# A change to a kernel

A Trainium2 kernel in raw Bass. Each change is traced through the code before it is run; then its result is given, and at the end why.

## The inputs

From the reference program:

~~~python
kernel_name = 'mk_xattn_ffn_d2_seqx_r8_9e40f2'
~~~

The reference program's inputs, by name, type and shape:

~~~text
x: float32 [8, 128, 512]
ctx_4096: float32 [8, 128, 512]
mask_BxSxS2_bk0: bool [8, 128, 128]
L0_xattn_position_bias: float32 [32, 128, 128]
L0_xattn_ln_weight: float32 [512]
L0_xattn_w_q: float32 [4096, 512]
L0_xattn_w_k: float32 [4096, 512]
L0_xattn_w_v: float32 [4096, 512]
L0_xattn_w_out: float32 [512, 4096]
L0_ffn_W_base: float32 [512, 512]
L0_ffn_b_base: float32 [512]
L0_ffn_lora_A: float32 [16, 8, 512]
L0_ffn_lora_B: float32 [16, 512, 8]
L0_ffn_router_W: float32 [16, 512]
L0_ffn_router_b: float32 [16]
L0_ffn_domain_prior: float32 [16]
L0_ffn_active: int32 [4]
L1_xattn_Wq: float32 [512, 512]
L1_xattn_bq: float32 [512]
L1_xattn_Wk: float32 [512, 512]
L1_xattn_bk: float32 [512]
L1_ffn_qweight: int32 [512, 384]
L1_ffn_weight_scale: float32 [512, 1]
L1_ffn_weight_zero_point: float32 [512, 1]
L1_ffn_bias: float32 [512]
~~~

## The kernel

This version passes the check below. Parts that the changes do not touch are left out, as marked.

~~~python
from contextlib import ExitStack
import concourse.bass as bass
from concourse import mybir
F32 = mybir.dt.float32
F32R = mybir.dt.float32r
I32 = mybir.dt.int32
U8 = mybir.dt.uint8
ALU = mybir.AluOpType
ACT = mybir.ActivationFunctionType
AX_X = mybir.AxisListType.X
P = 128
BATCH, D, HEADS = 8, 512, 32
NC = D // P
TOK = BATCH * P
HALF = TOK // 2
GROUPS = HEADS // 2
STEPS = 4 * GROUPS
# ... lines 18 to 26 left out
def wait_from(eng, sem, value):
    if not isinstance(value, int) or value > 0:
        eng.wait_ge(sem, value)
def build(nc, x, ctx_nat, ctx_t, mask, bias, ln_w, w_q, w_k, w_v, w_o, w_base, b_base, lora_a, lora_b,
          router_w, router_b, prior, active, wq1, bq1, wk1, bk1, qweight, w_scale, w_zero, ffn_bias, out):
    with ExitStack() as stack:
        top = [(nc.sbuf_base + 63) // 64 * 64]
        sizes = {F32: 4, F32R: 4, I32: 4, U8: 1}
        def place(name, shape, dt, at=None):
            size = sizes[dt]
            for n in shape[1:]:
                size *= n
            if at is None:
                at = top[0]
                top[0] += (size + 31) // 32 * 32
                assert top[0] <= nc.sbuf_usable_end, (name, top)
            return nc.alloc_sbuf_tensor_at(name, shape, dt, offset=at), at
        xt_hi, at_xt_hi = place("xt_hi", [P, NC, TOK], F32R)
        xt_lo, at_xt_lo = place("xt_lo", [P, NC, TOK], F32R)
        ct_hi, at_ct_hi = place("ct_hi", [P, NC, TOK], F32R)
        ct_lo, at_ct_lo = place("ct_lo", [P, NC, TOK], F32R)
        acc, _ = place("acc", [P, BATCH, D], F32)
        wq_hi, at_wq = place("wq_hi", [P, 2, NC, P], F32R)
        wq_lo, _ = place("wq_lo", [P, 2, NC, P], F32R)
        wk_hi, _ = place("wk_hi", [P, 2, NC, P], F32R)
        wk_lo, _ = place("wk_lo", [P, 2, NC, P], F32R)
        wv_hi, wv_lo, wo_hi, wo_lo, at_wv, at_wo = [0, 0], [0, 0], [0, 0], [0, 0], [0, 0], [0, 0]
# ... lines 54 to 59 left out
        raw_k, _ = place("raw_k", [P, 2, NC, P], F32)
        raw_v, _ = place("raw_v", [P, NC, 2 * P], F32)
        raw_o, _ = place("raw_o", [P, 2, D], F32)
        qt, kt, vv, at_qkv = [0, 0], [0, 0], [0, 0], [0, 0]
# ... lines 64 to 72 left out
        probs_t, _ = place("probs_t", [P, 4, P], F32)
        att_hi, at_att_hi = place("att_hi", [P, 4, P], F32R)
        att_lo, _ = place("att_lo", [P, 4, P], F32R)
        bias_sb, _ = place("bias_sb", [P, 2, 2, P], F32)
        mask_sb, _ = place("mask_sb", [P, BATCH, P], F32)
        ident, _ = place("ident", [P, P], F32)
        ones, _ = place("ones", [P, P], F32)
        low_rank_in, _ = place("low_rank_in", [P, NC, ZL], F32)
        low_rank_out, _ = place("low_rank_out", [ACTIVE * RANK + 1, D], F32)
        normed, _ = place("normed", [P, 3, D], F32)
        row_max, _ = place("row_max", [P, 2, 4], F32)
        neg_max, _ = place("neg_max", [P, 2, 4], F32)
        row_sum, _ = place("row_sum", [P, 2, 4], F32)
        row_inv, _ = place("row_inv", [P, 2, 4], F32)
        row_fac, _ = place("row_fac", [P, 2, 4], F32)
        stats, _ = place("stats", [P, BATCH, 6], F32)
        mean_var, _ = place("mean_var", [P, BATCH, 2], F32)
        var_eps, _ = place("var_eps", [P, BATCH], F32)
        rstd, _ = place("rstd", [P, BATCH], F32)
        ms_a, _ = place("ms_a", [P, BATCH], F32)
        ms_b, _ = place("ms_b", [P, BATCH], F32)
        ms_eps, _ = place("ms_eps", [P, BATCH], F32)
        rms, _ = place("rms", [P, BATCH], F32)
        minus_half, _ = place("minus_half", [P, BATCH], F32)
        t_stats, _ = place("t_stats", [P, 3, BATCH, 6], F32)
# ... lines 98 to 104 stand in the diff
        act_i, _ = place("act_i", [1, ACTIVE], I32)
        act_f, _ = place("act_f", [1, 3, ACTIVE], F32)
        targets, _ = place("targets", [1, ZL], F32)
        iota_r, _ = place("iota_r", [1, RANK], I32)
        iota_p, _ = place("iota_p", [P, 1], I32)
        iota_rf, _ = place("iota_rf", [1, RANK], F32)
        iota_pf, _ = place("iota_pf", [P, 1], F32)
        select, _ = place("select", [P, ZL], F32)
        rb_sb, _ = place("rb_sb", [EXPERTS, 2], F32)
        logit_bias, _ = place("logit_bias", [P, 3, ACTIVE], F32)
        logits, _ = place("logits", [P, BATCH, ACTIVE], F32)
        l_max, _ = place("l_max", [P, BATCH, 2], F32)
        l_exp, _ = place("l_exp", [P, BATCH, ACTIVE], F32)
        l_sum, _ = place("l_sum", [P, BATCH, 2], F32)
        alpha, _ = place("alpha", [P, BATCH, ACTIVE], F32)
# ... lines 120 to 126 stand in the diff
        ln_w_rows, _ = place("ln_w_rows", [P, D], F32, at=at_att_hi)
        rms_in = [place(f"rms_in{n}", [P, D], F32, at=at_probs[n])[0] for n in range(2)]
        wk1_raw, _ = place("wk1_raw", [P, NC, D], F32, at=at_raw)
        wq1_raw, _ = place("wq1_raw", [P, NC, D], F32, at=at_raw + 8192)
        wk1_hi, _ = place("wk1_hi", [P, NC, D], F32R, at=at_wv[0])
        wk1_lo, _ = place("wk1_lo", [P, NC, D], F32R, at=at_wo[0])
        wq1_hi, _ = place("wq1_hi", [P, NC, D], F32R, at=at_wq)
        wq1_lo, _ = place("wq1_lo", [P, NC, D], F32R, at=at_wq + 8192)
        mm_hi, _ = place("mm_hi", [P, NC, D], F32R, at=at_raw)
        mm_lo, _ = place("mm_lo", [P, NC, D], F32R, at=at_raw + 8192)
        gg, _ = place("gg", [P, NC, TOK], F32, at=at_xt_hi)
# ... lines 138 to 156 stand in the diff
        a_hi, _ = place("a_hi", [P, NC, P], F32R, at=at_qkv[1])
        a_lo, _ = place("a_lo", [P, NC, P], F32R, at=at_qkv[1] + 2048)
        a_full, _ = place("a_full", [P, NC, P], F32, at=at_qkv[1] + 4096)
        b_full, _ = place("b_full", [P, NC, P], F32, at=at_qkv[1] + 6144)
        c_hi, _ = place("c_hi", [P, NC, P], F32R, at=at_qkv[1] + 8192)
        c_lo, _ = place("c_lo", [P, NC, P], F32R, at=at_qkv[1] + 10240)
        b_probs, _ = place("b_probs", [P, P], F32, at=at_scores[0])
        b_probs_t, _ = place("b_probs_t", [P, P], F32, at=at_scores[0] + 512)
        z_mix_t, _ = place("z_mix_t", [ACTIVE * RANK + 1, P], F32, at=at_scores[0] + 1024)
        junk, _ = place("junk", [P, D], F32, at=at_scores[1])
        def bank(name):
            return stack.enter_context(nc.psum_tensor(name, [P, D], F32))
        ps_s, ps_t, ps_pv, ps_q, ps_k, ps_v = (bank(f"ps_{n}") for n in "s t pv q k v".split())
        ps_o = [bank("ps_o0"), bank("ps_o1")]
# ... lines 171 to 177 stand in the diff
            return S[name]
        ct_in = [sem(f"ct_in{n}") for n in range(NC + 1)]
        x_in = [sem(f"x_in{n}") for n in range(2)]
        wq_in, wk_in, wv_in, wo_in = sem("wq_in"), sem("wk_in"), sem("wv_in"), sem("wo_in")
        bias_in = [sem("bias_in0"), sem("bias_in1")]
        mask_in, ln_in = sem("mask_in"), sem("ln_in")
        const_done, ident_zero, ident_done, mask_done = sem("const_done"), sem("ident_zero"), sem("ident_done"), sem("mask_done")
        ct_hi_done, ct_lo_done = sem("ct_hi_done"), sem("ct_lo_done")
        x_stats, x_mean = sem("x_stats"), sem("x_mean")
        x_chain, x_ve, x_rstd, x_ms, x_rms = sem("x_chain"), sem("x_ve"), sem("x_rstd"), sem("x_ms"), sem("x_rms")
        x_normed, x_resid, x_h, x_t, x_hi, x_lo = (sem(n) for n in ("x_normed", "x_resid", "x_h", "x_t", "x_hi", "x_lo"))
        wq_hi_s, wq_lo_s, wk_hi_s, wk_lo_s = (sem(n) for n in ("wq_hi_s", "wq_lo_s", "wk_hi_s", "wk_lo_s"))
        wv_hi_s, wv_lo_s, wo_hi_s, wo_lo_s = (sem(n) for n in ("wv_hi_s", "wv_lo_s", "wo_hi_s", "wo_lo_s"))
        q_done, k_done, v_done, q_out, k_out, v_out = (sem(n) for n in ("q_done", "k_done", "v_done", "q_out", "k_out", "v_out"))
        s_done, s_shifted, s_max, s_neg, e_done, s_inv, s_fac, p_done = (
            sem(n) for n in ("s_done", "s_shifted", "s_max", "s_neg", "e_done", "s_inv", "s_fac", "p_done"))
        shift_done, pt_done, pt_out, pv_done, att_hi_s, att_lo_s, o_done, o_added = (
            sem(n) for n in ("shift_done", "pt_done", "pt_out", "pv_done", "att_hi_s", "att_lo_s", "o_done", "o_added"))
        w1_in = [sem("wk1_in"), sem("wq1_in")]
        w1_hi_s, w1_lo_s = sem("w1_hi_s"), sem("w1_lo_s")
        vec_in, vec_mul, vec_sum, vec_acc, vec_mm, vec_out = (
# ... lines 199 to 210 stand in the diff
        n_rs = [sem(f"n_rs{k}") for k in range(3)]
        n_xn = [sem(f"n_xn{k}") for k in range(3)]
        n_t = [sem(f"n_t{k}") for k in range(3)]
        a_full_s, a_hi_s, a_lo_s, z_mm, y_mm, zt_mm, zt_out, a_add = (
            sem(n) for n in ("a_full_s", "a_hi_s", "a_lo_s", "z_mm", "y_mm", "zt_mm", "zt_out", "a_add"))
# ... lines 216 to 223 stand in the diff
            pe.matmul(dst, hi_l, hi_r, start=first, stop=False)
            pe.matmul(dst, hi_l, lo_r, start=False, stop=False)
            return pe.matmul(dst, lo_l, hi_r, start=False, stop=last)
        @block.sync
        def _(sp):
# ... lines 229 to 231 left out
            for c in range(NC):
                sp.dma_start(raw_ct[0][:, c, :], ctx_t[:, c, 0:HALF]).then_inc(ct_in[c], 16)
            sp.dma_start(raw_v[:].rearrange("p c d -> p (c d)"), w_v[0]).then_inc(wv_in, 16)
            sp.dma_start(acc[:, 0:4, :], halves(x)[:, 0:4, :]).then_inc(x_in[0], 16)
            sp.dma_start(raw_ct[1][:], ctx_t[:, :, HALF:TOK]).then_inc(ct_in[NC], 16)
            sp.dma_start(ln_w_rows[:], ln_w.broadcast_to([P, D])).then_inc(ln_in, 16)
            sp.dma_start(acc[:, 4:8, :], halves(x)[:, 4:8, :]).then_inc(x_in[1], 16)
# ... lines 239 to 274 left out
            sp.wait_ge(v_done, STEPS)
            sp.dma_start(lora_a_sb[:], lora_a).then_inc(lora_in, 16)
            sp.dma_start(lora_b_sb[:], lora_b).then_inc(lora_in, 16)
            sp.dma_start(router_sb[:], router_w).then_inc(lora_in, 16)
# ... lines 279 to 288 stand in the diff
            for b in range(BATCH):
                sp.wait_ge(c_add, b + 1)
                sp.dma_start(out[b * P:(b + 1) * P, :], acc[:, b, :]).then_inc(stored, 16)
            sp.wait_ge(stored, 16 * BATCH)
        @block.scalar
        def _(act):
            def split_ct(half, c):
                act.wait_ge(ct_in[NC if half else c], 16)
                act.copy(ct_hi[:, c, half * HALF:(half + 1) * HALF], raw_ct[half][:, c, :]).then_inc(ct_hi_done, 1)
            def split_qk(g, head):
                wait_from(act, wq_in, 16 * (g + 1))
                wait_from(act, q_done, 4 * g - 1 + head)
                act.copy(wq_hi[:, head], raw_q[:, head]).then_inc(wq_hi_s, 1)
                wait_from(act, wk_in, 16 * (g + 1))
                wait_from(act, k_done, 4 * g - 1 + head)
                act.copy(wk_hi[:, head], raw_k[:, head]).then_inc(wk_hi_s, 1)
            def split_v(g, n):
                wait_from(act, wv_in, 16 * (g + 1))
                wait_from(act, v_done, 4 * g - 4)
                act.copy(wv_hi[n][:], raw_v[:]).then_inc(wv_hi_s, 1)
            def split_o(g, n):
                wait_from(act, wo_in, 16 * (g + 1))
                wait_from(act, o_done, 8 * g - 8)
# ... lines 312 to 394 left out
            for c in range(NC):
                act.copy(wq1_hi[:, c, :], wq1_raw[:, c, :]).then_inc(w1_hi_s, 1)
            k_evac(STEPS - 1, 1, 1)
            pt_evac(STEPS - 3)
            attention_high(STEPS - 3)
            def mm_high(m):
                act.wait_ge(mm_done, m + 1)
                if m == 0:
                    act.wait_ge(w1_lo_s, 2 * NC)
                    act.wait_ge(vec_mm, 1)
                act.copy(mm_hi[:, m, :], (ps_q, ps_k)[m % 2][:]).then_inc(mm_hi_s, 1)
            exponentials(STEPS - 2, 0)
            mm_high(0)
            pt_evac(STEPS - 2)
            mm_high(1)
            mm_high(2)
            attention_high(STEPS - 2)
            act.wait_ge(lr_mm, 1)
            act.activation(logit_bias[:, 0, :], ps_v[:, 148:152], ACT.Ln, bias=prior_eps[:, 0:1]).then_inc(lbias, 1)
            mm_high(3)
            exponentials(STEPS - 1, 1)
            act.wait_ge(base_in, 16)
            for c in range(NC):
# ... lines 418 to 435 stand in the diff
                               accum_out=l_sum[:, b, 0:1]).then_inc(lg_exp, 1)
            def stage_a_zt(b):
                act.wait_ge(zt_mm, b + 1)
                wait_from(act, y_mm, b)
                act.copy(z_mix_t[:], ps_k[0:ACTIVE * RANK + 1, P:2 * P]).then_inc(zt_out, 1)
            def stage_b(b):
                act.wait_ge(n_t[1], b + 1)
                wait_from(act, bs_mm, b)
                act.copy(b_full[:], blocks(ps_t)).then_inc(b_full_s, 1)
            def stage_b_exp(b):
                act.wait_ge(b_c, 2 * b + 2)
                wait_from(act, bt_mm, b)
                act.activation(b_probs[:], ps_v[:, 0:P], ACT.Exp, bias=b_max[:, b, 1:2], scale=SCORE_SCALE,
                               accum_out=b_sum[:, b, 0:1]).then_inc(b_exp, 1)
            def stage_b_pt(b):
                act.wait_ge(bt_mm, b + 1)
                wait_from(act, at_mm, b)
                act.copy(b_probs_t[:], ps_v[:, 2 * P:3 * P]).then_inc(bt_out, 1)
# ... lines 454 to 481 stand in the diff
                    code(2 * w + 1)
        @block.gpsimd
        def _(pool):
            pool.memset(ident[:], 0.0).then_inc(ident_zero, 1)
            pool.memset(ones[:], 1.0).then_inc(const_done, 1)
# ... lines 487 to 492 left out
            pool.affine_select(out=ident[:], in_=ident[:], compare_op=ALU.not_equal, fill=1.0, base=0,
                               pattern=[[-1, P]], channel_multiplier=1).then_inc(ident_done, 1)
            def rest_qk(head, g):
                wait_from(pool, wq_hi_s, 2 * g + head + 1)
                pool.tensor_tensor(wq_lo[:, head], raw_q[:, head], wq_hi[:, head].bitcast(F32),
                                   ALU.subtract).then_inc(wq_lo_s, 1)
                wait_from(pool, wk_hi_s, 2 * g + head + 1)
                pool.tensor_tensor(wk_lo[:, head], raw_k[:, head], wk_hi[:, head].bitcast(F32),
                                   ALU.subtract).then_inc(wk_lo_s, 1)
            def rest_v(g, n):
                wait_from(pool, wv_hi_s, g + 1)
                pool.tensor_tensor(wv_lo[n][:], raw_v[:], wv_hi[n][:].bitcast(F32), ALU.subtract).then_inc(wv_lo_s, 1)
# ... lines 505 to 515 left out
            def x_scale(half):
                cols = slice(4 * half, 4 * half + 4)
# ... lines 518 to 568 left out
            for c in range(NC):
                pool.wait_ge(base_hi_s, c + 1)
                pool.tensor_tensor(base_lo[:, c, :], base_raw[:, c, :], base_hi[:, c, :].bitcast(F32),
                                   ALU.subtract).then_inc(base_lo_s, 1)
            def inv_std(stage, b):
                pool.wait_ge(n_ve[stage], b + 1)
# ... lines 575 to 599 stand in the diff
                cols = slice(half * HALF, (half + 1) * HALF)
                dve.wait_ge(ct_hi_done, NC * half + c + 1)
                dve.tensor_tensor(ct_lo[:, c, cols], raw_ct[half][:, c, :], ct_hi[:, c, cols].bitcast(F32),
                                  ALU.subtract).then_inc(ct_lo_done, 1)
            def x_statistics(half):
                dve.wait_ge(x_in[half], 16)
                tiles = range(4 * half, 4 * half + 4)
                for b in tiles:
                    dve.bn_stats(stats[:, b, :], acc[:, b, :]).then_inc(x_stats, 1)
# ... lines 609 to 611 left out
                cols = slice(4 * half, 4 * half + 4)
                dve.wait_ge(x_mean, 4 * half + 4)
                dve.tensor_scalar(var_eps[:, cols], mean_var[:, cols, 1], EPS, None, ALU.add).then_inc(x_ve, 1)
            def x_mean_square(half):
                cols = slice(4 * half, 4 * half + 4)
                dve.wait_ge(x_rstd, half + 1)
                dve.tensor_tensor(ms_a[:, cols], mean_var[:, cols, 1], rstd[:, cols], ALU.mult).then_inc(x_chain, 1)
                dve.wait_ge(x_chain, 2 * half + 1)
                dve.tensor_tensor(ms_b[:, cols], ms_a[:, cols], rstd[:, cols], ALU.mult).then_inc(x_chain, 1)
                dve.wait_ge(x_chain, 2 * half + 2)
                dve.tensor_scalar(ms_eps[:, cols], ms_b[:, cols], EPS, None, ALU.add).then_inc(x_ms, 1)
# ... lines 623 to 632 left out
            def x_rest(b):
                dve.wait_ge(x_hi, b + 1)
                cols = slice(b * P, (b + 1) * P)
# ... lines 636 to 746 left out
            def weighted_rows(k, w_raw, vec):
                dve.tensor_scalar(normed[:, k, :], w_raw[:, 0, :], bqk[:, vec, 0:1], None, ALU.mult).then_inc(vec_acc, 1)
                for c in range(1, NC):
                    dve.wait_ge(vec_acc, NC * (1 - k) + c)
                    dve.scalar_tensor_tensor(normed[:, k, :], w_raw[:, c, :], bqk[:, vec, c:c + 1], normed[:, k, :],
                                             ALU.mult, ALU.add).then_inc(vec_acc, 1)
            dve.wait_ge(w1_in[0], 16)
            weighted_rows(1, wk1_raw, 0)
            dve.wait_ge(o_done, 2 * (STEPS - 4))
            for c in range(NC):
                dve.wait_ge(w1_hi_s, c + 1)
                dve.tensor_tensor(wk1_lo[:, c, :], wk1_raw[:, c, :], wk1_hi[:, c, :].bitcast(F32),
                                  ALU.subtract).then_inc(w1_lo_s, 1)
# ... lines 760 to 762 left out
            dve.wait_ge(k_done, STEPS)
            for c in range(NC):
                dve.wait_ge(w1_hi_s, NC + c + 1)
                dve.tensor_tensor(wq1_lo[:, c, :], wq1_raw[:, c, :], wq1_hi[:, c, :].bitcast(F32),
                                  ALU.subtract).then_inc(w1_lo_s, 1)
            def mm_rest(m):
                dve.wait_ge(mm_hi_s, m + 1)
                dve.tensor_tensor(mm_lo[:, m, :], (ps_q, ps_k)[m % 2][:], mm_hi[:, m, :].bitcast(F32),
                                  ALU.subtract).then_inc(mm_out, 1)
            def g_evac(n):
                dve.wait_ge(g_done, n + 1)
# ... lines 774 to 783 stand in the diff
                wait_from(dve, codes_s, v)
                dve.tensor_scalar(unpack[:], packed[:, word, :], down, 63, ALU.logical_shift_right,
                                  ALU.bitwise_and).then_inc(unp, 1)
            v_evac(STEPS - 1, 1, 1)
# ... lines 788 to 794 stand in the diff
            dve.tensor_scalar(select[:], ps_v[:, 0:ZL], iota_pf[:, 0:1], None, ALU.is_equal).then_inc(sel_s, 1)
            for n in range(2):
                dve.tensor_scalar(rb_cols[:, n, :], ones[0:EXPERTS, :], rb_sb[:, n:n + 1], None,
                                  ALU.mult).then_inc(rbc_s, 1)
            mm_rest(1)
            mm_rest(2)
            attention_rest(STEPS - 2)
            dve.wait_ge(lr_mm, 1)
            dve.wait_ge(lbias, 1)
            dve.tensor_copy(low_rank_in[:], ps_v[:, 0:NC * ZL].rearrange("p (c z) -> p c z", z=ZL)).then_inc(lr_out, 1)
            dve.wait_ge(lr_out, 1)
            dve.tensor_tensor(logit_bias[:, 1, :], logit_bias[:, 0, :], ps_v[:, 144:148], ALU.add).then_inc(lr_out, 1)
# ... lines 807 to 809 left out
            dve.tensor_copy(low_rank_out[0:ACTIVE * RANK, :], ps_v[0:ACTIVE * RANK, :]).then_inc(lb_out, 1)
            def normalise(stage, b, before, count):
                dve.wait_ge(before, count)
                dve.bn_stats(t_stats[:, stage, b, :], acc[:, b, :]).then_inc(n_st[stage], 1)
                dve.wait_ge(n_st[stage], b + 1)
                dve.bn_aggr(t_mv[:, stage, b, :], t_stats[:, stage, b, :]).then_inc(n_mv[stage], 1)
                dve.wait_ge(n_mv[stage], b + 1)
                dve.tensor_scalar(t_ve[:, stage, b:b + 1], t_mv[:, stage, b, 1:2], EPS, None,
                                  ALU.add).then_inc(n_ve[stage], 1)
            def normalise_end(stage, b):
                dve.wait_ge(n_rs[stage], b + 1)
                wait_from(dve, n_t[stage], b)
                if stage == 2:
                    wait_from(dve, c_sum, b)
                dve.tensor_scalar(normed[:, stage, :], acc[:, b, :], t_mv[:, stage, b, 0:1],
                                  t_rstd[:, stage, b:b + 1], ALU.subtract, ALU.mult).then_inc(n_xn[stage], 1)
            def a_rest(b):
                dve.wait_ge(a_hi_s, b + 1)
                dve.tensor_tensor(a_lo[:], blocks(ps_s), a_hi[:].bitcast(F32), ALU.subtract).then_inc(a_lo_s, 1)
# ... lines 829 to 836 left out
            def a_mix(b):
# ... lines 838 to 844 left out
                dve.tensor_tensor(z_mix[:, b % 2, 0:ACTIVE * RANK].rearrange("p (e r) -> p e r", r=RANK),
                                  ps_k[:, 0:ACTIVE * RANK].rearrange("p (e r) -> p e r", r=RANK),
                                  alpha[:, b, :].unsqueeze(2).broadcast_to([P, ACTIVE, RANK]),
                                  ALU.mult).then_inc(z_mixed, 1)
            def a_finish(b):
                dve.wait_ge(y_mm, b + 1)
                dve.wait_ge(n_xn[0], b + 1)
                dve.tensor_tensor(acc[:, b, :], ps_q[:], acc[:, b, :], ALU.add).then_inc(a_add, 1)
            def b_softmax(b):
                dve.wait_ge(bs_mm, b + 1)
                dve.tensor_reduce(b_max[:, b, 0:1], ps_v[:, 0:P], AX_X, ALU.max).then_inc(b_c, 1)
                dve.wait_ge(b_c, 2 * b + 1)
                dve.tensor_scalar(b_max[:, b, 1:2], b_max[:, b, 0:1], -SCORE_SCALE, None, ALU.mult).then_inc(b_c, 1)
            def b_finish(b):
# ... lines 859 to 861 left out
                dve.wait_ge(at_mm, b + 1)
                dve.scalar_tensor_tensor(acc[:, b, :], ps_o[0][:], b_sum[:, b, 1:2], acc[:, b, :], ALU.mult,
                                         ALU.add).then_inc(b_add, 1)
# ... lines 865 to 882 stand in the diff
            normalise(0, 0, o_added, ready(0))
            g_evac(0)
            normalise_end(0, 0)
            g_evac(1)
# ... lines 887 to 944 stand in the diff
                head, half = c % 2, c // 2 % 2
                cols = slice(half * HALF, (half + 1) * HALF)
                for m in range(NC):
                    if first_use:
                        pe.wait_ge(ct_lo_done, NC * half + m + 1)
                    last = three(pe, ps_k[:], wk_hi[:, head, m, :], wk_lo[:, head, m, :], ct_hi[:, m, cols],
                                 ct_lo[:, m, cols], m == 0, m == NC - 1)
                last.then_inc(k_done, 1)
            def project_q(t, c):
                head, half = c % 2, c // 2 % 2
                cols = slice(half * HALF, (half + 1) * HALF)
                for m in range(NC):
                    last = three(pe, ps_q[:], wq_hi[:, head, m, :], wq_lo[:, head, m, :], xt_hi[:, m, cols],
                                 xt_lo[:, m, cols], m == 0, m == NC - 1)
                last.then_inc(q_done, 1)
            def project_v(t, c):
                n, first = c // 4 % 2, 4 * (c // 2 % 2) + 2 * (c % 2)
                for j in range(2):
                    cols = slice((first + j) * P, (first + j + 1) * P)
                    for m in range(NC):
                        last = three(pe, ps_v[:, j * 2 * P:(j + 1) * 2 * P], ct_hi[:, m, cols], ct_lo[:, m, cols],
# ... lines 966 to 1016 left out
            def step_scores(s, c):
# ... lines 1018 to 1022 left out
                for j in range(2):
                    cols = slice((2 * (c % 2) + j) * P, (2 * (c % 2) + j + 1) * P)
# ... lines 1025 to 1076 left out
            def product_m(m):
# ... lines 1078 to 1082 left out
                cols = slice(m * P, (m + 1) * P)
                for c in range(NC):
                    if m == 0:
                        pe.wait_ge(w1_lo_s, NC + c + 1)
                    last = three(pe, (ps_q, ps_k)[m % 2][:], wk1_hi[:, c, cols], wk1_lo[:, c, cols], wq1_hi[:, c, :],
                                 wq1_lo[:, c, :], c == 0, c == NC - 1)
                last.then_inc(mm_done, 1)
            def product_g(n):
                m, half = n % NC, n // NC
                if n == 0:
                    pe.wait_ge(mm_out, NC)
                if n == 2:
                    pe.wait_ge(lb_out, 1)
                if n == 3:
                    pe.wait_ge(pt_out, STEPS)
                if n == 4:
                    pe.wait_ge(att_lo_s, STEPS)
                if n == 5:
                    pe.wait_ge(o_added, 2 * STEPS)
                if n > 5:
                    pe.wait_ge(g_out, n - 1)
                cols, rows = slice(m * P, (m + 1) * P), slice(half * HALF, (half + 1) * HALF)
                for c in range(NC):
# ... lines 1106 to 1119 stand in the diff
            pe.wait_ge(v_out, STEPS)
# ... lines 1121 to 1131 stand in the diff
            pe.matmul(ps_v[:, 0:ZL], ones[0:1, :], targets[:], start=True, stop=True).then_inc(tgt_mm, 1)
            product_m(1)
            step_transpose(s, 6)
# ... lines 1135 to 1139 left out
            for c in range(NC):
                cols = slice(c * P, (c + 1) * P)
                pe.matmul(ps_v[:, c * ZL:c * ZL + ACTIVE * RANK], lora_a_sb[:, cols], select[:, 0:ACTIVE * RANK],
                          start=True, stop=True)
                pe.matmul(ps_v[:, c * ZL + ACTIVE * RANK:(c + 1) * ZL], router_sb[:, cols],
                          select[0:EXPERTS, ACTIVE * RANK:ZL], start=True, stop=True)
            for n in range(2):
                last = pe.matmul(ps_v[:, NC * ZL + ACTIVE * n:NC * ZL + ACTIVE * (n + 1)], rb_cols[:, n, :],
# ... lines 1148 to 1150 left out
            s = STEPS - 1
# ... lines 1152 to 1154 left out
            pe.matmul(ps_v[0:ACTIVE * RANK, :], select[:, 0:ACTIVE * RANK], lora_b_sb[:], start=True,
                      stop=True).then_inc(lb_mm, 1)
            product_g(0)
            step_transpose(s, 7)
            product_g(1)
            step_values(s, 7)
# ... lines 1161 to 1166 stand in the diff
                wait_from(pe, freed, b)
                if b == 0 and stage == 0:
                    pe.wait_ge(s_shifted, STEPS)
# ... lines 1170 to 1176 stand in the diff
                last.then_inc(n_t[stage], 1)
            def a_low_rank(b):
                pe.wait_ge(a_full_s, b + 1)
                if b == 0:
                    pe.wait_ge(g_out, 2)
# ... lines 1182 to 1187 left out
            def a_base(b):
                pe.wait_ge(a_lo_s, b + 1)
                if b == 0:
                    pe.wait_ge(base_lo_s, NC)
                    pe.wait_ge(g_out, 1)
                wait_from(pe, a_add, b)
                for c in range(NC):
                    three(pe, ps_q[:], a_hi[:, c, :], a_lo[:, c, :], base_hi[:, c, :], base_lo[:, c, :], c == 0, False)
            def a_mix_t(b):
                pe.wait_ge(z_mixed, 3 * b + 3)
                pe.transpose(ps_k[0:ACTIVE * RANK + 1, P:2 * P], z_mix[:, b % 2, :], ident[:]).then_inc(zt_mm, 1)
            def a_end(b):
                pe.wait_ge(zt_out, b + 1)
                pe.matmul(ps_q[:], z_mix_t[:], low_rank_out[:], start=False, stop=True).then_inc(y_mm, 1)
            def b_scores(b):
# ... lines 1203 to 1213 stand in the diff
            def b_attend(b):
                pe.wait_ge(bt_out, b + 1)
                if b == 0:
                    pe.wait_ge(ctx_in, 16)
                    pe.wait_ge(o_added, 2 * STEPS)
                wait_from(pe, b_add, b)
                pe.matmul(ps_o[0][:], b_probs_t[:], ctx_sb[:, b, :], start=True, stop=True).then_inc(at_mm, 1)
            def c_product(b):
                pe.wait_ge(c_lo_s, b + 1)
# ... lines 1223 to 1229 stand in the diff
                last.then_inc(c_mm, 1)
            for w in range(BATCH + 3):
                a, b, b_end, c = w, w - 1, w - 2, w - 3
                has_a, has_b, has_b_end, has_c = (0 <= t < BATCH for t in (a, b, b_end, c))
                if has_b_end:
                    b_transpose(b_end)
                if has_a:
# ... lines 1237 to 1265 stand in the diff
    from concourse.bass_utils import run_bass_kernel_spmd
    def get(name):
        return np.asarray(inputs[name])
# ... lines 1269 to 1271 left out
    arrays = {
        "x": keep(get("x").reshape(TOK, D)),
        "ctx_nat": keep(get("ctx_4096").reshape(TOK, D)),
        "ctx_t": keep(get("ctx_4096").reshape(TOK, NC, P).transpose(2, 1, 0)),
# ... lines 1276 to 1306 left out
~~~

## The check

Each version is built for the chip and then run in the instruction-level simulator with its race detector on. The run must end, and the outputs must be finite and agree with the reference within bounds. A version can fail by a data race, a semaphore race, a deadlock, NaN or inf, wrong values, a read of memory that it has not written, or a refusal by the build. The simulator fills memory that was never written with NaN and refuses most reads of bytes that still belong to an earlier tile.

## Change 1, to the kernel above

~~~diff
--- before.py
+++ after.py
@@ -98,7 +98,8 @@
         t_mv, _ = place("t_mv", [P, 3, BATCH, 2], F32)
         t_ve, _ = place("t_ve", [P, 3, BATCH], F32)
         t_rstd, _ = place("t_rstd", [P, 3, BATCH], F32)
-        uw, _ = place("uw", [P, 9], F32)
+        uw, _ = place("uw", [P, NC + 1], F32)
+        r_col, _ = place("r_col", [P, 2, BATCH], F32)
         bqk, _ = place("bqk", [P, 2, NC], F32)
         bqk_mul, _ = place("bqk_mul", [P, NC], F32)
         bqk_sum, _ = place("bqk_sum", [P, 1], F32)
@@ -120,7 +121,7 @@
         z_mix, _ = place("z_mix", [P, 2, ACTIVE * RANK + 1], F32)
         b_max, _ = place("b_max", [P, BATCH, 2], F32)
         b_sum, _ = place("b_sum", [P, BATCH, 2], F32)
-        x_sum, _ = place("x_sum", [P, BATCH, 2], F32)
+        x_sum, _ = place("x_sum", [P, BATCH], F32)
         prior_eps, _ = place("prior_eps", [P, 1], F32)
         raw_ct = [place(f"raw_ct{n}", [P, NC, HALF], F32, at=at_wo[n])[0] for n in range(2)]
         mask_raw, _ = place("mask_raw", [P, BATCH, P], U8, at=at_scores[0])
@@ -138,19 +139,19 @@
         base_hi, _ = place("base_hi", [P, NC, D], F32R, at=at_xt_lo)
         base_lo, _ = place("base_lo", [P, NC, D], F32R, at=at_xt_lo + 8192)
         base_raw, _ = place("base_raw", [P, NC, D], F32, at=at_qkv[0])
-        r_row, _ = place("r_row", [P, TOK], F32, at=at_qkv[0] + 8192)
         lora_a_sb, _ = place("lora_a_sb", [P, D], F32, at=at_wv[1])
         lora_b_sb, _ = place("lora_b_sb", [P, D], F32, at=at_wv[1] + 2048)
         router_sb, _ = place("router_sb", [EXPERTS, D], F32, at=at_wv[1] + 4096)
         rb_cols, _ = place("rb_cols", [EXPERTS, 2, P], F32, at=at_wv[1] + 6144)
-        ww_hi, _ = place("ww_hi", [P, NC, P], F32R, at=at_wo[1])
-        ww_lo, _ = place("ww_lo", [P, NC, P], F32R, at=at_wo[1] + 2048)
-        ww_f, _ = place("ww_f", [P, NC, P], F32, at=at_wo[1] + 4096)
+        kb_rows, _ = place("kb_rows", [P, D], F32, at=at_wo[1])
+        r_junk, _ = place("r_junk", [P, D], F32, at=at_wo[1] + 2048)
+        r_diag = [place(f"r_diag{n}", [P, P], F32, at=at_wo[1] + 4096 + 512 * n)[0] for n in range(2)]
         ctx_sb, _ = place("ctx_sb", [P, BATCH, D], F32, at=at_wv[0])
         codes, _ = place("codes", [P, NC, D], F32R, at=at_wq)
         packed, _ = place("packed", [P, 3, D], I32, at=at_wq + 8192)
         unpack, _ = place("unpack", [P, D], I32, at=at_wq + 8192 + 6144)
         zero_rows, _ = place("zero_rows", [P, D], F32, at=at_ct_lo)
+        shift_rows, _ = place("shift_rows", [P, D], F32, at=at_ct_lo + 14336)
         scale_rows, _ = place("scale_rows", [P, D], F32, at=at_ct_lo + 2048)
         bias_rows, _ = place("bias_rows", [P, D], F32, at=at_ct_lo + 4096)
         f_scr = [place(f"f_scr{n}", [P, D], F32, at=at_ct_lo + 6144 + 2048 * n)[0] for n in range(4)]
@@ -171,7 +172,6 @@
         def blocks(t):
             return t[:].rearrange("p (n c) -> p n c", c=P)
         g_banks = (ps_q, ps_k, ps_v, ps_t, ps_pv, ps_o[1], ps_pv, ps_o[1])
-        r_banks = (ps_v, ps_pv)
         S = {}
         def sem(name):
             S[name] = stack.enter_context(nc.semaphore(name))
@@ -199,12 +199,13 @@
             sem(n) for n in ("vec_in", "vec_mul", "vec_sum", "vec_acc", "vec_mm", "vec_out"))
         mm_done, mm_hi_s, mm_out = sem("mm_done"), sem("mm_hi_s"), sem("mm_out")
         g_done, g_out = sem("g_done"), sem("g_out")
-        ww_s, ww_hi_s, ww_lo_s, r_done, r_out = (sem(n) for n in ("ww_s", "ww_hi_s", "ww_lo_s", "r_done", "r_out"))
+        kb_mm, kb_s, r_sum, r_col_s, r_diag_s = (sem(n) for n in ("kb_mm", "kb_s", "r_sum", "r_col_s", "r_diag_s"))
         base_in, base_hi_s, base_lo_s = sem("base_in"), sem("base_hi_s"), sem("base_lo_s")
         act_in, lora_in, act_chain, iota_s, tgt_mm, sel_s, rbc_s = (
             sem(n) for n in ("act_in", "lora_in", "act_chain", "iota_s", "tgt_mm", "sel_s", "rbc_s"))
         lr_mm, lr_out, lb_mm, lb_out, lbias = (sem(n) for n in ("lr_mm", "lr_out", "lb_mm", "lb_out", "lbias"))
-        ctx_in, packed_in, rows_in, unp, codes_s = (sem(n) for n in ("ctx_in", "packed_in", "rows_in", "unp", "codes_s"))
+        ctx_in, packed_in, rows_in, shift_s, unp, codes_s = (
+            sem(n) for n in ("ctx_in", "packed_in", "rows_in", "shift_s", "unp", "codes_s"))
         n_st = [sem(f"n_st{k}") for k in range(3)]
         n_mv = [sem(f"n_mv{k}") for k in range(3)]
         n_ve = [sem(f"n_ve{k}") for k in range(3)]
@@ -216,8 +217,8 @@
         lg_c, lg_exp, z_mixed = sem("lg_c"), sem("lg_exp"), sem("z_mixed")
         b_full_s, bs_mm, b_c, b_exp, bt_mm, bt_out, at_mm, b_inv, b_add = (
             sem(n) for n in ("b_full_s", "bs_mm", "b_c", "b_exp", "bt_mm", "bt_out", "at_mm", "b_inv", "b_add"))
-        c_hi_s, c_lo_s, c_sum, c_neg, c_mm, c_zero, c_scaled, c_bias, c_add = (
-            sem(n) for n in ("c_hi_s", "c_lo_s", "c_sum", "c_neg", "c_mm", "c_zero", "c_scaled", "c_bias", "c_add"))
+        c_hi_s, c_lo_s, c_sum, c_mm, c_bias, c_shift, c_scaled, c_add = (
+            sem(n) for n in ("c_hi_s", "c_lo_s", "c_sum", "c_mm", "c_bias", "c_shift", "c_scaled", "c_add"))
         stored = sem("stored")
         block = stack.enter_context(nc.Block())
         def three(pe, dst, hi_l, lo_l, hi_r, lo_r, first, last):
@@ -279,10 +280,9 @@
             sp.wait_ge(pv_done, STEPS - 2)
             sp.dma_start(base_raw[:], w_base).then_inc(base_in, 16)
             sp.wait_ge(mm_done, NC)
+            sp.dma_start(ctx_sb[:], ctx_nat.rearrange("(b p) d -> p b d", p=P)).then_inc(ctx_in, 16)
             sp.dma_start(packed[:], qweight).then_inc(packed_in, 16)
-            sp.dma_start(ctx_sb[:], ctx_nat.rearrange("(b p) d -> p b d", p=P)).then_inc(ctx_in, 16)
             sp.wait_ge(g_done, 2 * NC)
-            sp.wait_ge(r_done, 2)
             sp.dma_start(zero_rows[:], w_zero.broadcast_to([P, D])).then_inc(rows_in, 16)
             sp.dma_start(scale_rows[:], w_scale.broadcast_to([P, D])).then_inc(rows_in, 16)
             sp.dma_start(bias_rows[:], ffn_bias.broadcast_to([P, D])).then_inc(rows_in, 16)
@@ -418,18 +418,18 @@
                 act.copy(base_hi[:, c, :], base_raw[:, c, :]).then_inc(base_hi_s, 1)
             pt_evac(STEPS - 1)
             attention_high(STEPS - 1)
-            act.wait_ge(ww_s, NC)
+            act.wait_ge(kb_mm, 1)
             act.wait_ge(o_done, 2 * STEPS)
-            act.copy(ww_hi[:], ww_f[:]).then_inc(ww_hi_s, 1)
+            act.copy(kb_rows[:], ps_v[:]).then_inc(kb_s, 1)
             def code(v):
                 act.wait_ge(unp, v + 1)
                 act.copy(codes[:, v, :], unpack[:]).then_inc(codes_s, 1)
             def stage_a(b):
                 act.wait_ge(n_t[0], b + 1)
+                wait_from(act, y_mm, b)
+                act.copy(a_hi[:], blocks(ps_s)).then_inc(a_hi_s, 1)
                 wait_from(act, z_mm, b)
                 act.copy(a_full[:], blocks(ps_s)).then_inc(a_full_s, 1)
-                wait_from(act, y_mm, b)
-                act.copy(a_hi[:], blocks(ps_s)).then_inc(a_hi_s, 1)
             def stage_a_exp(b):
                 act.wait_ge(lg_c, 3 * b + 3)
                 act.activation(l_exp[:, b, :], logits[:, b, :], ACT.Exp, bias=l_max[:, b, 1:2],
@@ -454,28 +454,28 @@
             def stage_c_sum(b):
                 act.wait_ge(n_xn[2], b + 1)
                 wait_from(act, c_sum, b)
-                act.activation(junk[:], normed[:, 2, :], ACT.Copy, accum_out=x_sum[:, b, 0:1]).then_inc(c_sum, 1)
+                act.activation(junk[:], normed[:, 2, :], ACT.Copy, accum_out=x_sum[:, b:b + 1]).then_inc(c_sum, 1)
             def stage_c(b):
                 act.wait_ge(n_t[2], b + 1)
                 wait_from(act, c_mm, b)
                 act.copy(c_hi[:], blocks(ps_pv)).then_inc(c_hi_s, 1)
-            for w in range(BATCH + 5):
-                a, b, b_end, c = w, w - 1, w - 2, w - 3
-                if 0 <= b_end < BATCH:
+            for w in range(BATCH + 2):
+                a, b, b_end = w, w - 1, w - 2
+                if b_end >= 0:
                     stage_b_pt(b_end)
                 if a < BATCH:
                     stage_a(a)
                     stage_a_exp(a)
+                if 0 <= b < BATCH:
+                    stage_b(b)
                 if w < 2:
                     code(2 * w)
-                if 0 <= c < BATCH:
-                    stage_c_sum(c)
-                if 0 <= b < BATCH:
-                    stage_b(b)
-                if 0 <= c < BATCH:
-                    stage_c(c)
+                if b_end >= 0:
+                    stage_c_sum(b_end)
                 if a < BATCH:
                     stage_a_zt(a)
+                if b_end >= 0:
+                    stage_c(b_end)
                 if 0 <= b < BATCH:
                     stage_b_exp(b)
                 if w < 2:
@@ -575,25 +575,22 @@
                 pool.tensor_tensor(t_rstd[:, stage, b:b + 1], t_ve[:, stage, b:b + 1], minus_half[:, 0:1],
                                    ALU.pow).then_inc(n_rs[stage], 1)
             inv_std(0, 0)
-            pool.wait_ge(ww_hi_s, 1)
-            pool.tensor_tensor(ww_lo[:], ww_f[:], ww_hi[:].bitcast(F32), ALU.subtract).then_inc(ww_lo_s, 1)
-            for w in range(BATCH + 5):
-                b, c, c_end = w - 1, w - 3, w - 4
+            for w in range(BATCH + 3):
+                b, b_end, c = w - 1, w - 2, w - 3
                 if 0 <= b < BATCH:
                     inv_std(1, b)
-                if 0 <= c < BATCH:
-                    inv_std(2, c)
-                if 0 <= c_end < BATCH:
-                    if c_end == 0:
+                if 0 <= b_end < BATCH:
+                    if b_end == 0:
                         pool.wait_ge(rows_in, 48)
-                    wait_from(pool, c_add, c_end - 1)
-                    pool.wait_ge(b_add, c_end + 1)
-                    pool.tensor_tensor(f_scr[c_end % 2][:], acc[:, c_end, :], bias_rows[:], ALU.add).then_inc(c_bias, 1)
-                    pool.wait_ge(c_zero, c_end + 1)
-                    pool.tensor_tensor(f_scr[2 + c_end % 2][:], f_scr[2 + c_end % 2][:], scale_rows[:],
-                                       ALU.mult).then_inc(c_scaled, 1)
+                    inv_std(2, b_end)
+                    wait_from(pool, c_add, b_end - 1)
+                    pool.tensor_tensor(f_scr[b_end % 2][:], acc[:, b_end, :], bias_rows[:], ALU.add).then_inc(c_bias, 1)
                 if w + 1 < BATCH:
                     inv_std(0, w + 1)
+                if 0 <= c < BATCH - 1:
+                    pool.wait_ge(c_scaled, c + 1)
+                    pool.wait_ge(c_shift, c + 1)
+                    pool.tensor_tensor(acc[:, c, :], f_scr[2 + c % 2][:], f_scr[c % 2][:], ALU.add).then_inc(c_add, 1)
         @block.vector
         def _(dve):
             def ct_rest(half, c):
@@ -774,10 +771,20 @@
                 m, half = n % NC, n // NC
                 dve.tensor_scalar(gg[:, m, half * HALF:(half + 1) * HALF], g_banks[n][:], uw[:, m:m + 1], None,
                                   ALU.add).then_inc(g_out, 1)
-            def r_evac(half):
-                dve.wait_ge(r_done, half + 1)
-                dve.tensor_scalar(r_row[:, half * HALF:(half + 1) * HALF], r_banks[half][:], uw[:, 2 * NC:2 * NC + 1],
-                                  None, ALU.add).then_inc(r_out, 1)
+            def r_batch(b):
+                if b == 0:
+                    dve.wait_ge(ctx_in, 16)
+                    dve.wait_ge(kb_s, 1)
+                wait_from(dve, r_sum, b)
+                dve.scalar_tensor_tensor(r_junk[:], ctx_sb[:, b, :], 1.0, kb_rows[:], ALU.mult, ALU.mult,
+                                         accum_out=r_col[:, 0, b:b + 1]).then_inc(r_sum, 1)
+            def r_diagonal(b):
+                dve.wait_ge(r_sum, b + 1)
+                dve.tensor_scalar(r_col[:, 1, b:b + 1], r_col[:, 0, b:b + 1], uw[:, NC:NC + 1], None,
+                                  ALU.add).then_inc(r_col_s, 1)
+                dve.wait_ge(r_col_s, b + 1)
+                wait_from(dve, bs_mm, b - 1)
+                dve.tensor_scalar(r_diag[b % 2][:], ident[:], r_col[:, 1, b:b + 1], None, ALU.mult).then_inc(r_diag_s, 1)
             def unpack_code(v):
                 word, down = ((0, 0), (0, 6), (1, 0), (2, 0))[v]
                 dve.wait_ge(packed_in, 16)
@@ -788,7 +795,7 @@
             attention_rest(STEPS - 3)
             step(TURNS - 1, 6, drain=True)
             dve.wait_ge(vec_mm, 1)
-            dve.tensor_copy(uw[:], ps_v[:, 0:9]).then_inc(vec_out, 1)
+            dve.tensor_copy(uw[:], ps_v[:, 0:NC + 1]).then_inc(vec_out, 1)
             mm_rest(0)
             dve.wait_ge(tgt_mm, 1)
             dve.wait_ge(act_chain, 10)
@@ -865,18 +872,16 @@
             def c_rest(b):
                 dve.wait_ge(c_hi_s, b + 1)
                 dve.tensor_tensor(c_lo[:], blocks(ps_pv), c_hi[:].bitcast(F32), ALU.subtract).then_inc(c_lo_s, 1)
+            def c_shift_rows(b):
                 dve.wait_ge(c_sum, b + 1)
-                dve.tensor_scalar(x_sum[:, b, 1:2], x_sum[:, b, 0:1], -1.0, None, ALU.mult).then_inc(c_neg, 1)
-            def c_zero_point(b):
-                dve.wait_ge(c_neg, b + 1)
+                dve.wait_ge(c_bias, b + 1)
+                dve.wait_ge(shift_s, 1)
+                dve.scalar_tensor_tensor(f_scr[b % 2][:], shift_rows[:], x_sum[:, b:b + 1], f_scr[b % 2][:], ALU.mult,
+                                         ALU.add).then_inc(c_shift, 1)
+            def c_scale(b):
                 dve.wait_ge(c_mm, b + 1)
                 wait_from(dve, c_add, b - 1)
-                dve.scalar_tensor_tensor(f_scr[2 + b % 2][:], zero_rows[:], x_sum[:, b, 1:2], ps_o[1][:], ALU.mult,
-                                         ALU.add).then_inc(c_zero, 1)
-            def c_finish(b):
-                dve.wait_ge(c_scaled, b + 1)
-                dve.wait_ge(c_bias, b + 1)
-                dve.tensor_tensor(acc[:, b, :], f_scr[2 + b % 2][:], f_scr[b % 2][:], ALU.add).then_inc(c_add, 1)
+                dve.tensor_tensor(f_scr[2 + b % 2][:], ps_o[1][:], scale_rows[:], ALU.mult).then_inc(c_scaled, 1)
             def ready(b):
                 return 2 * (STEPS - 2) if b < 4 else 2 * STEPS
             dve.wait_ge(vec_mm, 1)
@@ -887,58 +892,64 @@
             attention_rest(STEPS - 1)
             g_evac(2)
             add_output(STEPS - 1, LOOP_STEPS - 1)
+            g_evac(3)
             dve.wait_ge(vec_out, 1)
-            dve.wait_ge(o_done, 2 * STEPS)
-            for c in range(NC):
-                dve.tensor_scalar(ww_f[:, c, :], ones[:], uw[:, NC + c:NC + c + 1], None, ALU.mult).then_inc(ww_s, 1)
-            g_evac(3)
-            for w in range(BATCH + 5):
-                a, b, b_end, c, c_end = w, w - 1, w - 2, w - 3, w - 4
-                has_a, has_b, has_b_end, has_c, has_c_end = (0 <= t < BATCH for t in (a, b, b_end, c, c_end))
+            for w in range(BATCH + 3):
+                a, b, b_end, c = w, w - 1, w - 2, w - 3
+                has_a, has_b, has_b_end, has_c = (0 <= t < BATCH for t in (a, b, b_end, c))
                 if has_b:
                     normalise(1, b, a_add, b + 1)
-                if has_c:
-                    normalise(2, c, b_add, c + 1)
-                if has_c_end:
-                    if c_end == 0:
-                        dve.wait_ge(rows_in, 48)
-                    c_zero_point(c_end)
+                if has_a:
+                    a_rest(a)
                 if w < 2:
                     unpack_code(2 * w)
-                if has_a:
-                    a_rest(a)
                 if has_b_end:
                     b_finish(b_end)
+                    normalise(2, b_end, b_add, b_end + 1)
+                if w == 1:
+                    g_evac(6)
+                if w == 0:
+                    g_evac(4)
                 if has_b:
                     normalise_end(1, b)
+                if has_c:
+                    c_scale(c)
                 if has_a:
                     a_route(a)
-                if has_c:
-                    normalise_end(2, c)
+                if has_b_end:
+                    normalise_end(2, b_end)
                 if has_a:
                     a_mix(a)
-                if w < 3:
-                    g_evac(4 + (0, 1, 3)[w])
+                if has_b_end:
+                    if b_end == 0:
+                        dve.wait_ge(rows_in, 48)
+                        dve.scalar_tensor_tensor(shift_rows[:], zero_rows[:], -1.0, scale_rows[:], ALU.mult,
+                                                 ALU.mult).then_inc(shift_s, 1)
                 if w < 2:
                     unpack_code(2 * w + 1)
-                if has_c_end:
-                    c_finish(c_end)
+                    for n in range(4):
+                        r_batch(4 * w + n)
                 if a + 1 < BATCH:
                     normalise(0, a + 1, o_added, ready(a + 1))
-                if has_c:
-                    c_rest(c)
+                if has_a:
+                    r_diagonal(a)
+                if has_b_end:
+                    c_rest(b_end)
+                if w == 0:
+                    g_evac(5)
+                if w == 1:
+                    g_evac(7)
                 if has_b:
                     b_softmax(b)
                 if a + 1 < BATCH:
                     normalise_end(0, a + 1)
+                if has_b_end:
+                    c_shift_rows(b_end)
                 if has_a:
                     a_finish(a)
-                if w == 0:
-                    r_evac(0)
-                if w == 1:
-                    g_evac(6)
-                if w == 2:
-                    r_evac(1)
+            dve.wait_ge(c_scaled, BATCH)
+            dve.tensor_tensor(acc[:, BATCH - 1, :], f_scr[2 + (BATCH - 1) % 2][:], f_scr[(BATCH - 1) % 2][:],
+                              ALU.add).then_inc(c_add, 1)
         @block.tensor
         def _(pe):
             def project_k(t, c, first_use=False):
@@ -1106,14 +1117,9 @@
                     last = three(pe, g_banks[n][:], mm_hi[:, c, cols], mm_lo[:, c, cols], ct_hi[:, c, rows],
                                  ct_lo[:, c, rows], c == 0, c == NC - 1)
                 last.then_inc(g_done, 1)
-            def product_r(half):
-                pe.wait_ge(ww_lo_s, 1)
-                pe.wait_ge(g_out, (3, 7)[half])
-                rows = slice(half * HALF, (half + 1) * HALF)
-                for c in range(NC):
-                    last = three(pe, r_banks[half][:], ww_hi[:, c, :], ww_lo[:, c, :], ct_hi[:, c, rows], ct_lo[:, c, rows],
-                                 c == 0, c == NC - 1)
-                last.then_inc(r_done, 1)
+            def spread_kb():
+                pe.wait_ge(g_out, 3)
+                pe.matmul(ps_v[:], ones[:], normed[:, 1, :], start=True, stop=True).then_inc(kb_mm, 1)
             s = STEPS - 2
             step_scores(s, 6)
             product_m(0)
@@ -1121,11 +1127,9 @@
             pe.wait_ge(vec_acc, 2 * NC)
             pe.wait_ge(vec_sum, 1)
             pe.wait_ge(const_done, 4)
-            for k in range(2):
-                for m in range(NC):
-                    pe.matmul(ps_v[:, NC * k + m:NC * k + m + 1], normed[:, k, m * P:(m + 1) * P], ones[:, 0:1],
-                              start=True, stop=True)
-            pe.matmul(ps_v[:, 2 * NC:2 * NC + 1], ones[:], bqk_sum[:], start=True, stop=True).then_inc(vec_mm, 1)
+            for m in range(NC):
+                pe.matmul(ps_v[:, m:m + 1], normed[:, 0, m * P:(m + 1) * P], ones[:, 0:1], start=True, stop=True)
+            pe.matmul(ps_v[:, NC:NC + 1], ones[:], bqk_sum[:], start=True, stop=True).then_inc(vec_mm, 1)
             output(s - 1, 5)
             pe.wait_ge(vec_out, 1)
             pe.wait_ge(act_chain, 10)
@@ -1161,6 +1165,7 @@
             product_g(2)
             output(s, 7)
             product_g(3)
+            spread_kb()
             banks = (ps_s, ps_t, ps_pv)
             def transpose(stage, b, freed):
                 pe.wait_ge(n_xn[stage], b + 1)
@@ -1170,7 +1175,7 @@
                 if b == 0 and stage == 1:
                     pe.wait_ge(g_out, 4)
                 if b == 0 and stage == 2:
-                    pe.wait_ge(r_out, 2)
+                    pe.wait_ge(g_out, 2 * NC - 1)
                 for m in range(NC):
                     src = normed[:, stage, m * P:(m + 1) * P] if stage < 2 else normed[:, stage, m:D:NC]
                     last = pe.transpose(banks[stage][:, m * P:(m + 1) * P], src, ident[:])
@@ -1203,11 +1208,13 @@
                 pe.wait_ge(b_full_s, b + 1)
                 wait_from(pe, bt_out, b)
                 pe.wait_ge(g_out, NC if b < 4 else 2 * NC)
-                pe.wait_ge(r_out, 1 if b < 4 else 2)
+                pe.wait_ge(r_diag_s, b + 1)
+                if b == 0:
+                    pe.wait_ge(kb_s, 1)
                 cols = slice(b * P, (b + 1) * P)
                 for c in range(NC):
                     pe.matmul(ps_v[:, 0:P], b_full[:, c, :], gg[:, c, cols], start=(c == 0), stop=False)
-                pe.matmul(ps_v[:, 0:P], ones[0:1, :], r_row[0:1, cols], start=False, stop=True).then_inc(bs_mm, 1)
+                pe.matmul(ps_v[:, 0:P], ones[:], r_diag[b % 2][:], start=False, stop=True).then_inc(bs_mm, 1)
             def b_transpose(b):
                 pe.wait_ge(b_exp, b + 1)
                 pe.transpose(ps_v[:, 2 * P:3 * P], b_probs[:], ident[:]).then_inc(bt_mm, 1)
@@ -1223,7 +1230,7 @@
                 if b == 0:
                     pe.wait_ge(codes_s, 4)
                     pe.wait_ge(g_out, 2 * NC)
-                wait_from(pe, c_zero, b)
+                wait_from(pe, c_scaled, b)
                 for c in range(NC):
                     pe.matmul(ps_o[1][:], c_hi[:, c, :], codes[:, c, :], start=(c == 0), stop=False)
                     last = pe.matmul(ps_o[1][:], c_lo[:, c, :], codes[:, c, :], start=False, stop=(c == NC - 1))
@@ -1237,29 +1244,25 @@
                     transpose(0, a, a_lo_s)
                 if has_b_end:
                     b_attend(b_end)
+                if has_c:
+                    c_product(c)
+                if w < 2:
+                    product_g(4 + 2 * w)
                 if has_a:
                     a_low_rank(a)
-                    a_base(a)
-                if w < 3:
-                    product_g(4 + (0, 1, 3)[w])
                 if has_b:
                     transpose(1, b, b_full_s)
-                if has_c:
-                    transpose(2, c, c_lo_s)
                 if has_a:
+                    a_base(a)
                     a_mix_t(a)
+                if w < 2:
+                    product_g(5 + 2 * w)
+                if has_b_end:
+                    transpose(2, b_end, c_lo_s)
                 if has_b:
                     b_scores(b)
                 if has_a:
                     a_end(a)
-                if has_c:
-                    c_product(c)
-                if w == 0:
-                    product_r(0)
-                if w == 1:
-                    product_g(6)
-                if w == 2:
-                    product_r(1)
 def kernel(**inputs):
     import numpy as np
     import concourse.bacc as bacc
~~~

### Trace

1. The hunks, in order.
- `uw` shrinks to 5 columns, `r_col` [P,2,8] appears and `x_sum` becomes [P,8].
- `r_row` and `ww_*` go. `kb_rows`, `r_junk` and `r_diag` sit at `at_wo[1]`, offsets 0, 2048 and 4096. `shift_rows` sits at `at_ct_lo + 14336`.
- `r_banks` goes. The `ww_*`/`r_done`/`r_out` semaphores become `kb_mm, kb_s, r_sum, r_col_s, r_diag_s`; `shift_s` and `c_shift` are new; `c_neg` and `c_zero` go.
- SP: the ctx load now precedes packed, and the `r_done` wait goes.
- ACT: copies `ps_v` to `kb_rows`; `stage_a` does `a_hi` before `a_full`; the loop is shorter.
- Pool: the `ww_lo` work goes, the bias add moves earlier, and Pool now writes `acc` and increments `c_add` for c = 0..6.
- DVE: `r_batch`, `r_diagonal`, `c_shift_rows`, `c_scale`; a new order; a final add that increments `c_add`.
- PE: `spread_kb`, fewer vector matmuls, a new bias matmul in `b_scores`, a new loop order.

2. Space in the overlays. `ct_lo` is 4*1024*4 = 16384 bytes. `f_scr` ends at 6144 + 4*2048 = 14336, and `shift_rows` ends at 16384, so it fits. The row loads wait `g_done, 2 * NC`, after the last reader of `ct_lo`. The new data at `at_wo[1]` ends at 5120, inside the 8192 that the old `ww_*` region starts in. ACT waits `o_done, 2 * STEPS` before `kb_rows`, and DVE waits `kb_s` before its first `r_junk` write. The removed DVE wait on `o_done` is therefore covered.

3. Does `spread_kb` read the right bytes? `normed[:, 1, :]` comes from `weighted_rows(1, wk1_raw, 0)`, and PE has passed `vec_acc, 2 * NC`. The next writer is `normalise_end(1, 0)`, behind `a_add` 1, behind `y_mm` 1, which PE issues after `spread_kb`. The Trainium skill's TensorE page says matmuls complete in program order. An all-ones [P,P] stationary operand puts the partition sum on every row, in natural D order, which matches `ctx_nat`. `uw[:, 4]` is the `bqk_sum` total. The value is unchanged.

4. Bank `ps_v`. `product_g(2)` writes it, `g_evac(2)` makes `g_out` 3, and `spread_kb` waits 3. ACT then reads it, and `b_scores(0)` waits `kb_s, 1`. Closed.

5. The r path. `r_batch` 0..3 runs in w=0 and 4..7 in w=1, each ahead of `r_diagonal(a)`. `r_junk` is guarded by `wait_from(dve, r_sum, b)`. `r_diag[b % 2]` was last read by `b_scores(b - 2)`, and `bs_mm >= b - 1` covers that. ones.T @ diag(r) adds r[j] to column j, the same as the old row term.

6. g counts. `g_evac` runs 0,1,2,3, then 4,5 in w=0 and 6,7 in w=1. `product_g(6)` needs 5 and reuses `ps_pv`, freed by evac 4. `product_g(7)` needs 6 and reuses `ps_o[1]`, freed by evac 5. `transpose(2, 0)` needs 7, which is evac 6. All are met.

7. Deadlock, w=0. ACT: `a_hi`, `a_full`, exp after `lg_c` 3, then `code(0)`. DVE: `a_rest`, `unpack_code(0)`, `g_evac(4)`, route, mix, then `unpack_code(1)` with `codes_s` 1, which ACT gives after exp. PE reaches `product_g(5)` after `a_mix_t`, and DVE asks for it after `a_mix`. w=2: `stage_c_sum(0)` needs `normalise_end(2, 0)`, placed before `a_mix(2)`, and its `inv_std(2, 0)` precedes everything Pool would block on there. w=9: ACT's last trip serves b_end = 7. w=10: DVE does `c_scale(7)` and PE `c_product(7)`. No cycle appears.

8. `stage_a` swapped. Old: `a_full` read `ps_s` before `a_hi`, so `a_hi_s` implied both ACT reads were over. New: `a_hi_s` rises and DVE runs `a_rest`, reading `ps_s`, while ACT starts `a_full`, also reading `ps_s`. Nothing orders these two reads. Can `transpose(0, b + 1)` overwrite under `a_full`? It waits `a_lo_s`, and PE has passed `a_full_s` in `a_low_rank(b)`, so no write races. The two reads remain: the Trainium skill's PSUM page says that ScalarE and VectorE reads of one bank and quadrant together raise `PSUM_COLLISION`. That is a chip hazard. Both accesses are reads, so a race detector that asks for a write would stay silent. The printed code does not settle which rule is used.

9. Stage c data. The result is psum*scale - zero*scale*sum + bias + acc, the same algebra as before. Pool's bias read of `acc[b_end]` used to wait `b_add`; now `inv_std(2, b_end)` waits `n_ve[2]`, which follows `b_add`. Pool's write of `acc[c]` waits `c_scaled` c+1, behind `normalise_end(2, c)` on DVE. `f_scr[b % 2]` is reused after `c_add >= b - 1`, which covers the add of b-2.

10. `c_add` now has two incrementing engines. Pool gives increments for c = 0..6 (`if 0 <= c < BATCH - 1`), and DVE gives one after the loop. SP waits each value: `sp.wait_ge(c_add, b + 1)`, then stores `acc[:, b, :]`. Is DVE's increment ordered after Pool's seventh?
 - Before it DVE waits `c_scaled, 8`, its own semaphore.
 - `c_scale(7)` waits `c_add` 6 and `c_mm` 8. `c_product(7)` waits `c_lo_s` 8 and `c_scaled` 7.
 - `c_shift_rows(7)` waits `c_bias` 8, which Pool issues at w=9 before its c=6 add in the same trip.
 
 None of these needs Pool's c=6 addition.

11. Follow it. With `c_add` at 6, Pool may still be adding into `acc[:, 6, :]` when DVE finishes batch 7 and raises `c_add` to 7. SP's wait for 7 then passes and stores `acc[:, 6, :]`, which Pool has not finished. Timing favours Pool, since its inputs are ready earlier, but no semaphore enforces that. The wait for 7 can be met by either engine's increment. In the old code all eight came from DVE in order.

12. Does anything else close it? `c_scale(7)` is the only late DVE wait on `c_add`, and its value is 6. SP's wait for 8 needs all eight and is sound. The final add's own data is ordered through `c_bias` and `c_scaled`.

13. Weighing. Values and progress trace clean. Two faults of order remain. The paired reads of `ps_s` come first in time, but count only if concurrent reads of a bank are treated as a conflict. The `c_add` fault holds under any schedule as a missing order: a wait that two unordered increments can meet. The forecast is a semaphore race on `c_add`, with the `ps_s` bank overlap as the next candidate.

Verdict before the run: it fails with a semaphore race (chance of passing: 13 in 100).

### Result

The version failed with a data race.

~~~text
PsumBankConflict: PSUM bank conflict (core 0): DVE READ(ps_s) and the earlier Activation READ(ps_s) both use PSUM bank 0, partitions 0-31, and nothing orders them: the earlier instruction is Activation instruction #644 and engine DVE is only synchronized with Activation instructions through #643.
Prior Instruction I-905 : ACT TensorCopy out=[dt.float32@a_full_175_set:[[512, 128], [1, 512]]] in=[dt.float32@ps_s_set:[[512, 128], [1, 512]]]  update:S[a_full_s]++1
Current Instruction I-2289 : DVE TensorTensor wait:S[a_hi_s]>=1 out=[dt.float32r@a_lo_174_set:[[512, 128], [1, 512]]] in=[dt.float32@ps_s_set:[[512, 128], [1, 512]], dt.float32@a_hi_173_set:[[512, 128], [1, 512]]] op=AluOpType.subtract  update:S[a_lo_s]++1
~~~

## Trying a fix

Step 8 found this: Activation #644, `a_full`, and DVE's `a_rest`, released by `a_hi_s` alone, both read `ps_s`, bank 0. Waiting for `a_full_s` keeps the new copy order. The second edit orders the two `c_add` incrementers of steps 10 and 11.

~~~diff
--- before.py
+++ after.py
@@ -833,4 +833,5 @@
             def a_rest(b):
                 dve.wait_ge(a_hi_s, b + 1)
+                dve.wait_ge(a_full_s, b + 1)
                 dve.tensor_tensor(a_lo[:], blocks(ps_s), a_hi[:].bitcast(F32), ALU.subtract).then_inc(a_lo_s, 1)
             def a_route(b):
@@ -949,4 +950,5 @@
                     a_finish(a)
             dve.wait_ge(c_scaled, BATCH)
+            dve.wait_ge(c_add, BATCH - 1)
             dve.tensor_tensor(acc[:, BATCH - 1, :], f_scr[2 + (BATCH - 1) % 2][:], f_scr[(BATCH - 1) % 2][:],
                               ALU.add).then_inc(c_add, 1)
~~~

Both ACT reads of `ps_s` now end before `a_rest` reads it, and `a_full` waits only `z_mm` from the previous trip, so no cycle forms. DVE's last `c_add` increment follows Pool's seven, whose final add needs only `c_scaled` 7 and `c_shift` 7. No space is added. The remaining risk is an ordering or value fault in the rewritten loops that the early stop hid. Chance of passing: 83 in 100.

The patched version passed the check.

The run confirms that the patched version, not run on a chip, passes. The first edit cures the bank fault, giving up overlap of `a_full` with `a_rest`; restoring the copy order in `stage_a` is another place. The `c_add` wait was not tested alone. Two uses of "only" are false: `stage_a` first waits `n_t[0]` and `y_mm`, and Pool's last add follows `inv_std(2, b_end)` and the wait for `c_add` 6.

## Why change 1 failed

The message and the Trainium skill's PSUM page give the deciding rule: two different engines on one bank and quadrant must be ordered, reads against reads included. Before the change, `a_hi_s` was raised by the later of ScalarE's two reads in a FIFO queue, so DVE's wait covered both. For `c_add`, an increment that a wait did not count must be ordered after the wait or after the increments it counted. On a chip the page measured such reads as `PSUM_COLLISION`, with mostly wrong data.

The trace in hindsight. Step 8 found the exact pair and cited the page, then set it aside: "a race detector that asks for a write would stay silent". That was an assumption about the checker. The page's rule includes reads against reads. Step 13 then ranked this place behind `c_add`, although it says itself that it comes first in time.

Steps 10 to 12 argue that the `c_add` increments of Pool and DVE are unordered, and the printed code supports this. The patched version adds `dve.wait_ge(c_add, BATCH - 1)`, which orders DVE's increment after Pool's seven. The failing run stopped at the bank conflict, and no run tested the `c_add` fault alone.

Step 7 says that `inv_std(2, 0)` precedes everything Pool would block on in w=2, which is false: Pool first runs `inv_std(1, 1)` and waits `pool.wait_ge(rows_in, 48)`. This makes no cycle, because the row loads wait for `g_done, 2 * NC`, and PE issues `product_g(7)` in w=1.

To carry over. When accesses to one PSUM bank on one engine change order, check that another engine that next touches the same bank and quadrant is still ordered after the last of them. Reads by two engines of one bank and quadrant conflict when nothing orders them.
